# A change to a kernel

A Trainium2 kernel in raw Bass. Each change is traced through the code before it is run; then its result is given, and at the end why.

## The inputs

From the reference program:

~~~python
kernel_name = 'mk_gnn_preln_d4_gnn_r8_c46b52'
~~~

The reference program's inputs, by name, type and shape:

~~~text
x: float32 [12500, 64]
src: int32 [212500]
dst: int32 [212500]
edge_attr_16: float32 [212500, 16]
edge_attr_2: float32 [212500, 2]
edge_attr_32: float32 [212500, 32]
L0_gnn_weights: float32 [2, 25, 64, 64]
L0_gnn_roots: float32 [2, 64, 64]
L0_gnn_biases: float32 [2, 64]
L0_gnn_final_w: float32 [64, 192]
L0_gnn_final_b: float32 [64]
L2_gnn_mW1: float32 [160, 128]
L2_gnn_mb1: float32 [128]
L2_gnn_mW2: float32 [128, 64]
L2_gnn_mb2: float32 [64]
L2_gnn_uW1: float32 [128, 128]
L2_gnn_ub1: float32 [128]
L2_gnn_uW2: float32 [128, 64]
L2_gnn_ub2: float32 [64]
L3_gnn_W0: float32 [64, 144]
L3_gnn_b0: float32 [64]
L3_gnn_W1: float32 [64, 144]
L3_gnn_b1: float32 [64]
L3_gnn_W2: float32 [64, 144]
L3_gnn_b2: float32 [64]
L3_gnn_g0: float32 [64]
L3_gnn_be0: float32 [64]
L3_gnn_g1: float32 [64]
L3_gnn_be1: float32 [64]
~~~

## The kernel

This version passes the check below. Parts that the changes do not touch are left out, as marked.

~~~python
import concourse.bass as bass
from concourse import mybir
from contextlib import ExitStack
P = 128
F = 64
TILES = 15
CHUNKS = 3
NB_STEP = 9
CELLS = 16
CELL_W = 4 * F
CAT_E = 17
FEAT_E = 32
HID = 128
# ... lines 14 to 18 left out
AX = mybir.AxisListType
# ... lines 20 to 22 left out
        self.groups = -(-edges // (TILES * P))
        self.tiles = self.groups * TILES
        step = P * NB_STEP
        self.rows = -(-(nodes + 1 + P) // step) * step
        self.blocks = self.rows // P
        self.steps = self.blocks // NB_STEP
class Route:
    def __init__(self, name, groups, chunks, chunk_tiles, sem):
        self.name, self.fast = name, name == "fast"
        self.groups, self.chunks, self.chunk_tiles = groups, chunks, chunk_tiles
        self.oh_ready = sem("oh_ready")
        self.chunk_done = sem("chunk_done")
        self.win_staged = sem("win_staged")
        self.slots_staged = sem("slots_staged")
        self.scattered = sem("scattered")
        self.prod_ready = sem("prod_ready")
        self.ea_staged = sem("ea_staged")
        self.ea_scattered = sem("ea_scattered")
        self.oh_turned = sem("oh_turned")
        self.oht_ready = sem("oht_ready")
        self.hid_done = sem("hid_done")
        self.hid_added = sem("hid_added")
        self.hid_ready = sem("hid_ready")
        self.qidx_in = sem("qidx_in")
        self.q_in = sem("q_in")
        self.q_copied = sem("q_copied")
        self.row_staged = sem("row_staged")
        self.row_ready = sem("row_ready")
        self.idx_in = [sem(f"idx_in{c}") for c in range(chunks)]
        self.gathered = [sem(f"gathered{c}") for c in range(chunks)]
        self.ea_in = [sem(f"ea_in{c}") for c in range(chunks)]
        self.ef_in = [sem(f"ef_in{c}") for c in range(chunks)]
class Links:
    def __init__(self, dve, done, step, per_step):
        self.dve, self.done, self.base, self.per_step, self.n = dve, done, step * per_step, per_step, 0
    def __call__(self, instruction):
        self.n += 1
        instruction.then_inc(self.done, 1)
        self.dve.wait_ge(self.done, self.base + self.n)
    def end(self):
        assert self.n == self.per_step, (self.n, self.per_step)
def gnn_program(nc, z, t):
    with ExitStack() as ctx:
        def sb(name, shape, dt=F32):
            return ctx.enter_context(nc.sbuf_tensor(name, shape, dt))
        def dram(name, shape, dt=F32):
            return nc.dram_tensor(name, shape, dt).ap()
        ctx.enter_context(nc.allow_non_contiguous_dma(reason="columns of 128 indices"))
        named = {}
        def sem(name):
            if name not in named:
                named[name] = ctx.enter_context(nc.semaphore(name))
            return named[name]
        t_cell = dram("t_cell", (z.rows * CELLS, CELL_W))
        t_gcn = dram("t_gcn", (z.rows, F))
        t_p = dram("t_p", (z.rows, HID))
        t_q = dram("t_q", (z.rows, HID))
# ... lines 80 to 87 stand in the diff
                  ("sum", t_mp[1], F, dram("acc5", (z.rows, F))),
                  ("sum", t_mp[2], F, dram("acc6", (z.rows, F)))]
        X = sb("X", [P, z.blocks, F])
        H = sb("H", [P, z.blocks, F])
# ... lines 92 to 99 left out
        INVD = sb("INVD", [P, z.blocks])
        DINV = sb("DINV", [P, z.blocks])
# ... lines 102 to 106 left out
        IDENT = sb("IDENT", [P, P])
# ... lines 108 to 113 left out
        STAT = sb("STAT", [P, 4, F])
# ... lines 115 to 118 left out
        MWE = sb("MWE", [FEAT_E, HID])
# ... lines 120 to 122 left out
        UB1 = sb("UB1", [HID, 1])
        UW2 = sb("UW2", [HID, F])
        UB2 = sb("UB2", [P, F])
        WDS = sb("WDS", [2 * F, 3, F])
# ... lines 127 to 138 stand in the diff
        OHT = sb("OHT", [P, TILES // CHUNKS, P])
# ... lines 140 to 160 stand in the diff
        R0 = 3
        per_step = {"turned": (1, 2, 2, 1, 2, 2, 2, 2), "copied": (1, 2, 2, 1, 2, 2, 2, 2),
                    "stage0": (1, 1, 1, 1, 0, 1, 1, 1), "stage1": (0, 1, 1, 0, 1, 1, 1, 1),
# ... lines 164 to 167 left out
        fast = Route("fast", z.groups, CHUNKS, TILES // CHUNKS, sem)
# ... lines 169 to 174 left out
        def per_route(eng, flag, run):
            with eng.If(flag):
                run(fast)
            with eng.Else():
                run(slow)
        def over_groups(eng, route, body):
# ... lines 181 to 192 stand in the diff
            eng.wait_ge(flag_ready, 1)
            return eng.value_load(FLAG[0:1, 0:1], min_val=0, max_val=1)
        @block.sync
        def _(sp):
            loaded, zero_ready, zeroed = sem("loaded"), sem("zero_ready"), sem("zeroed")
# ... lines 198 to 216 left out
            for dst, src in todo:
                sp.dma_start(dst, src).then_inc(loaded, 16)
            sem_loaded_total[0] = 16 * len(todo)
            sp.wait_ge(zero_ready, 1)
            hold(sp)
            n = 0
            for acc, width in [(p[3], p[3].shape[1]) for p in passes] + [(acc_ea, CAT_E)]:
# ... lines 224 to 230 stand in the diff
            sp.dma_start(cell_idx, SLOTF[:, :].bitcast(I32)).then_inc(sem("cell_stored"), 16)
            sp.wait_ge(sem("edges_ready"), 1)
            hold(sp)
            sp.dma_start(X[:, :, :], t["x"].rearrange("(b p) f -> p b f", p=P)).then_inc(sem("x_in"), 16)
            sp.wait_ge(zeroed, 16 * n)
            hold(sp)
            sp.wait_ge(sem("cell_stored"), 16)
            hold(sp)
# ... lines 239 to 257 stand in the diff
                    hold(sp)
# ... lines 259 to 272 stand in the diff
                with sp.Fori(1, z.steps) as k:
                    body(k, False)
            def run_pass(n):
                kind, table, width, acc = passes[n]
                def run(r):
                    base = r.groups * n
                    def body(i, first):
                        for c in range(r.chunks):
                            at = i * (r.chunks * r.chunk_tiles) + c * r.chunk_tiles
                            if not first:
                                sp.wait_ge(r.gathered[c], 16 * r.chunk_tiles * (base + i))
                                hold(sp)
                            src = cell_idx if kind == "spline" else t["src"]
                            sp.dma_start(IDX[:, c, 0:r.chunk_tiles], src[:, bass.ds(at, r.chunk_tiles)]
                                         ).then_inc(r.idx_in[c], 16)
                            if n == 0 or kind == "mlp":
                                if not first:
                                    sp.wait_ge(r.chunk_done, r.chunks * (base + i - 1) + c + 1)
                                    hold(sp)
                            if n == 0:
                                sp.dma_start(EA[:, c, 0:r.chunk_tiles, :],
                                             t["ea17"][:, bass.ds(at, r.chunk_tiles), :]).then_inc(r.ea_in[c], 16)
                            if kind == "mlp":
                                sp.dma_start(EF[:, c, 0:r.chunk_tiles * P],
                                             t["ef"][:, bass.ds(at * P, r.chunk_tiles * P)]).then_inc(r.ef_in[c], 16)
                                if c == 0:
                                    if not first:
                                        sp.wait_ge(r.q_in, 16 * i)
                                        hold(sp)
                                    sp.dma_start(QIDX[:, :], SLOTI[:, bass.ds(i, 1)]).then_inc(r.qidx_in, 16)
# ... lines 303 to 305 left out
            end_phase("n0", [(sem("n0_cells_stored0"), z.steps * even), (sem("n0_cells_stored1"), z.steps * odd)],
# ... lines 307 to 318 left out
            end_phase("n1", [(sem("n1_cells_stored0"), z.steps * even), (sem("n1_cells_stored1"), z.steps * odd)],
# ... lines 320 to 328 left out
            def n2(k, first):
                load_sums("n2", passes[1][3], k, first)
                store_rows("n2", t_gcn, k, SQ[:, :, :], "rows")
            over_steps(n2)
            end_phase("n2", [(sem("n2_rows_stored"), 16 * z.steps)], z.steps)
            run_pass(2)
# ... lines 335 to 343 stand in the diff
            over_steps(n3)
            end_phase("n3", [(sem("n3_p_stored"), 16 * z.steps), (sem("n3_q_stored"), 16 * z.steps)], z.steps)
# ... lines 346 to 351 left out
            sp.dma_start(t_mp[0].rearrange("(b p) c -> p b c", p=P), H[:, :, :]).then_inc(sem("mp0_stored"), 16)
# ... lines 353 to 367 left out
            sp.dma_start(t["out"].rearrange("(b p) f -> p b f", p=P), X[:, :, :]).then_inc(sem("out_stored"), 16)
# ... lines 369 to 371 left out
        def _(pool):
            ints = sem("ints")
            nc.gpsimd.iota(INT[:, 0:P], pattern=[[1, P]], base=0, channel_multiplier=0).then_inc(ints, 1)
# ... lines 375 to 377 left out
            nc.gpsimd.iota(INT[:, 0:z.blocks], pattern=[[P, z.blocks]], base=0, channel_multiplier=1).then_inc(ints, 1)
# ... lines 379 to 381 left out
            def run_pass(n):
                kind, table, width, acc = passes[n]
                def run(r):
                    base = r.groups * n
                    ct = r.chunk_tiles
                    def scatter(j):
# ... lines 388 to 392 left out
                        to = bass.IndirectOffsetOnAxis(ap=SIDX[:, 0:1], axis=0)
# ... lines 394 to 398 left out
                    def body(i, first):
                        if kind == "mlp":
                            pool.wait_ge(r.qidx_in, 16 * (i + 1))
                            if not first:
                                pool.wait_ge(r.q_copied, i)
                            hold(pool)
                            nc.gpsimd.indirect_dma_start(QG[:, :], None, t_q, bass.IndirectOffsetOnAxis(
                                ap=QIDX[:, 0:1], axis=0)).then_inc(r.q_in, 16)
                        for c in range(r.chunks):
                            pool.wait_ge(r.idx_in[c], 16 * (base + i + 1))
                            if not first:
                                pool.wait_ge(r.chunk_done, r.chunks * (base + i - 1) + c + 1)
                            hold(pool)
                            for j in range(ct):
                                nc.gpsimd.indirect_dma_start(
                                    G[:, c, j * width:(j + 1) * width], None, table,
                                    bass.IndirectOffsetOnAxis(ap=IDX[:, c, j:j + 1], axis=0)
                                ).then_inc(r.gathered[c], 16)
                            if not first and c == min(1, r.chunks - 1):
                                scatter(i - 1)
                    over_groups(pool, r, body)
                    scatter(r.groups - 1)
                    pool.wait_ge(r.scattered, 16 * (base + r.groups))
                    if n == 0:
                        pool.wait_ge(r.ea_scattered, 16 * r.groups)
# ... lines 424 to 429 left out
        def _(pe):
# ... lines 431 to 438 left out
            def turn(ph, k, r, rounds, src, cols, rows=P):
                pe.wait_ge(sem(f"stage{r}"), since(ph, f"stage{r}") + k + 1)
                hold(pe)
                for b in range(NB_STEP):
                    last = nc.tensor.transpose(psT[0:cols, b * P:(b + 1) * P], src[:, b, 0:cols], IDENT[:, :])
                last.then_inc(sem("turned"), 1)
                pe.wait_ge(sem("copied"), since(ph, "copied") + rounds * k + r + 1)
            def cells(ph, k, first):
# ... lines 447 to 456 stand in the diff
            def products(ph, k, what, lhs, rhs, width, per_bank, at=R0):
                for b in range(NB_STEP):
                    col = (at + b // per_bank) * 512 + b % per_bank * width
                    for n, (lh, rh) in enumerate(zip(lhs, rhs)):
                        last = nc.tensor.matmul(PS[:, col:col + width], lh[:, b * P:(b + 1) * P], rh,
                                                start=(n == 0), stop=(n == len(lhs) - 1))
                last.then_inc(sem(f"{ph}_{what}"), 1)
            def over_steps(body):
                body(0, True)
                with pe.Fori(1, z.steps) as k:
                    body(k, False)
            def run_pass(n):
                kind, table, width, acc = passes[n]
                out_w = acc.shape[1]
# ... lines 471 to 500 stand in the diff
                                pe.wait_ge(r.ea_in[c], 16 * (i + 1))
                            if c == 0 and not first:
                                pe.wait_ge(r.win_staged, base + i)
                                if n == 0:
                                    pe.wait_ge(r.ea_staged, i)
                            if n == 0:
# ... lines 507 to 527 stand in the diff
                cells("n0", k, first)
            over_steps(n0)
            pe.wait_ge(phase_done, 1)
            run_pass(0)
            pe.wait_ge(pass_done, 1)
            pe.wait_ge(sem("wk1_in"), 16)
# ... lines 534 to 541 stand in the diff
            over_steps(n1)
            pe.wait_ge(phase_done, 2)
# ... lines 544 to 559 left out
            run_pass(3)
            pe.wait_ge(pass_done, 4)
# ... lines 562 to 568 stand in the diff
                turn("n4", k, 1, 2, ST, P)
                for j in range(NB_STEP // 3):
                    last = nc.tensor.matmul(bank(R0 + j, 3 * P), UW1[:, :], HT[:, j * 3 * P:(j + 1) * 3 * P],
                                            start=True, stop=True)
                last.then_inc(sem("n4_u_ps"), 1)
# ... lines 574 to 592 left out
        def _(act):
            copy = ACT.Copy
            def turned(ph, k, r, rounds, rows, to=HT):
                act.wait_ge(sem("turned"), since(ph, "turned") + rounds * k + r + 1)
                nc.scalar.activation(to[0:rows, :], psT[0:rows, :], copy).then_inc(sem("copied"), 1)
            def root(ph, k):
                act.wait_ge(sem("var"), since(ph, "var") + k + 1)
# ... lines 600 to 609 stand in the diff
                with act.Fori(1, z.steps) as k:
                    body(k, False)
            def run_pass(n):
                kind, table, width, acc = passes[n]
# ... lines 614 to 633 stand in the diff
                            if n == 0:
                                act.wait_ge(r.ea_scattered, 16 * i)
                        if n == 0:
# ... lines 637 to 643 stand in the diff
                root("n0", k)
                turned("n0", k, 0, 1, F)
                cells("n0", k)
# ... lines 647 to 651 left out
            nc.scalar.activation(DINV[:, :], INVD[:, :], ACT.Sqrt).then_inc(sem("invroot_ready"), 1)
# ... lines 653 to 667 left out
            act.wait_ge(pass_done, 3)
            def n3(k, first):
# ... lines 670 to 675 stand in the diff
                    last = nc.scalar.activation(TP[:, 2 * j:2 * j + m, :], src[:, :, 0:HID], copy)
                last.then_inc(sem("n3_p_ready"), 1)
                for j in range(-(-NB_STEP // 2)):
                    m = min(2, NB_STEP - 2 * j)
                    src = bank(R0 + j, m * 2 * HID).rearrange("p (b w) -> p b w", w=2 * HID)
                    last = nc.scalar.activation(TQ[:, 2 * j:2 * j + m, :], src[:, :, HID:2 * HID], copy)
                last.then_inc(sem("n3_q_ready"), 1)
# ... lines 683 to 686 left out
            def n4(k, first):
# ... lines 688 to 690 left out
                for j in range(NB_STEP // 3):
                    last = nc.scalar.activation(UT[:, j * 3 * P:(j + 1) * 3 * P], bank(R0 + j, 3 * P), ACT.Relu,
                                                bias=UB1[:, 0:1])
                last.then_inc(sem("n4_u_ready"), 1)
# ... lines 695 to 709 left out
        def _(dve):
# ... lines 711 to 713 left out
            def link(instruction):
                count[0] += 1
                instruction.then_inc(setup, 1)
                dve.wait_ge(setup, count[0])
            def bc(ap, shape):
                return ap.unsqueeze(2).to_broadcast(shape)
            v.memset(MW1[F:F + 1, 0:HID], 0.0).then_inc(sem("weights_zeroed"), 1)
# ... lines 721 to 727 stand in the diff
            link(v.tensor_scalar(MASK[:, :], MASK[:, :], float(z.nodes), None, ALU.is_lt))
            link(v.tensor_scalar(IDENT[:, :], IOTA[:, :], PIDX[:, 0:1], None, ALU.is_equal))
# ... lines 730 to 735 left out
            base = STAT[:, 0:4, :].rearrange("p a f -> p (a f)")[:, 0:z.groups]
# ... lines 737 to 745 left out
            v.tensor_tensor(SMALL[:, 0:1], SMALL[:, 1:2], SMALL[:, 2:3], ALU.add).then_inc(sem("misfits_ready"), 1)
# ... lines 747 to 774 left out
            NF = [P, NB_STEP, F]
# ... lines 776 to 779 left out
            def part(a, k):
                return a[:, bass.ds(k * NB_STEP, NB_STEP)]
            def norm(ph, k, link):
# ... lines 783 to 791 left out
                dve.wait_ge(sem("rstd"), since(ph, "rstd") + k + 1)
                link(v.tensor_scalar(XC[:, :, :], XC[:, :, :], 0.0, None, ALU.max))
# ... lines 794 to 804 stand in the diff
            def finish(ph):
                v.tensor_copy(SMALL[:, 3:4], PIDX[:, :]).then_inc(sem("dve"), 1)
            def run_pass(n):
                kind, table, width, acc = passes[n]
# ... lines 809 to 814 stand in the diff
                            shape = [P, ct, P]
                            if not first:
                                dve.wait_ge(r.chunk_done, r.chunks * (base + i - 1) + c + 1)
                            if r.fast:
                                of, slots = REL, IOTA[:, :]
                            else:
                                hold(dve)
                                v.tensor_copy(ROWS[:, :], SLOTF[:, bass.ds(i, 1)].to_broadcast([P, P])
                                              ).then_inc(r.row_staged, 1)
                                dve.wait_ge(r.row_ready, base + i + 1)
                                of, slots = DSTF, ROW
                            v.tensor_tensor(OH[:, c, 0:ct, :], bc(of[:, bass.ds(at, ct)], shape),
                                            slots.unsqueeze(1).to_broadcast(shape), ALU.is_equal).then_inc(r.oh_ready, 1)
                            if kind == "spline":
                                dve.wait_ge(r.gathered[c], 16 * ct * (base + i + 1))
# ... lines 830 to 840 stand in the diff
                            col = DSTF[:, bass.ds(i, 1)]
                            hold(dve)
                            v.tensor_copy(ROWS[:, :], col.to_broadcast([P, P])).then_inc(sem("tile_staged"), 1)
# ... lines 844 to 849 left out
                            link(v.scalar_tensor_tensor(out=SLOTF[:, bass.ds(i, 1)], in0=SMALL[:, 1:2],
                                                        scalar=SMALL[:, 0:1], in1=col, op0=ALU.mult, op1=ALU.add))
                            hold(dve)
# ... lines 853 to 858 stand in the diff
                norm("n0", k, link)
                stage("n0", k, 0, part(H, k))
                cells("n0", k)
# ... lines 862 to 878 left out
            dlink(v.scalar_tensor_tensor(out=DINV[:, :], in0=S17[:, :, 16], scalar=0.0, in1=DINV[:, :],
                                         op0=ALU.is_gt, op1=ALU.mult))
# ... lines 881 to 894 stand in the diff
                cells("n1", k)
# ... lines 896 to 898 left out
            dve.wait_ge(phase_done, 2)
# ... lines 900 to 906 stand in the diff
                dve.wait_ge(sem("n2_f_ps"), k + 1)
                f = PS[:, 6 * 512:6 * 512 + NB_STEP * F].rearrange("p (b w) -> p b w", w=F)
                link(v.tensor_tensor(part(X, k), part(X, k), f, ALU.add))
# ... lines 910 to 912 left out
                v.tensor_tensor(SQ[:, :, :], part(H, k), bc(part(DINV, k), NF), ALU.mult).then_inc(sem("n2_rows_ready"), 1)
# ... lines 914 to 918 left out
            dve.wait_ge(pass_done, 3)
# ... lines 920 to 926 stand in the diff
                if not first:
                    dve.wait_ge(sem("n3_q_stored"), 16 * k)
                stage("n3", k, 0, part(H, k))
# ... lines 930 to 935 left out
            def n4(k, first):
                link = Links(dve, sem("n4_link"), k, 13)
# ... lines 938 to 945 left out
                v.tensor_tensor(ST[:, :, F:2 * F], agg, XC[:, :, :], ALU.add).then_inc(sem("stage1"), 1)
# ... lines 947 to 954 left out
            for l in range(3):
# ... lines 956 to 959 left out
                def n5(k, first):
                    link = Links(dve, sem(f"{ph}_link"), k, 3 if l < 2 else 4)
# ... lines 962 to 968 stand in the diff
                    m = PS[:, R0 * 512:R0 * 512 + NB_STEP * F].rearrange("p (b w) -> p b w", w=F)
# ... lines 970 to 981 left out
                blink = Links(dve, sem(f"{ph}_bn"), 0, 13)
# ... lines 983 to 992 left out
                v.tensor_reduce(STAT[:, 0, :], D.rearrange(by_f), AX.X, ALU.add).then_inc(sem(f"{ph}_colsum"), 1)
# ... lines 994 to 1002 left out
                v.tensor_scalar(H[:, :, :], H[:, :, :], 0.0, None, ALU.max).then_inc(sem(f"{ph}_normed"), 1)
                blink.n = 13
sem_loaded_total = [0]
def kernel(**inputs):
# ... lines 1007 to 1039 left out
    t = {n: nc.dram_tensor(f"in_{n}", arrays[f"in_{n}"].shape, mybir.dt.from_np(arrays[f"in_{n}"].dtype),
                           kind="ExternalInput").ap() for n in w}
# ... lines 1042 to 1045 left out
~~~

## The check

Each version is built for the chip and then run in the instruction-level simulator with its race detector on. The run must end, and the outputs must be finite and agree with the reference within bounds. A version can fail by a data race, a semaphore race, a deadlock, NaN or inf, wrong values, a read of memory that it has not written, or a refusal by the build. The simulator fills memory that was never written with NaN and refuses most reads of bytes that still belong to an earlier tile. The race detector takes semaphore waits and drains, with what follows from them, as order. Queue order serves between TensorE's matmuls and transposes, except in the row-tile case below; on another engine it does not order a compute instruction's write after an earlier compute instruction's read, whatever the distance. It also counts as data races, when nothing orders them, two engines on one PSUM bank and 32-partition quadrant, reads included; two matmuls from different row tiles of one tiling mode into one bank and quadrant; and two Pool instructions in which different Q7 cores both read or both write the same 16 partitions, the cores being counted from each operand's start partition. A wait on an engine's compute instruction covers its earlier compute instructions. Most reads of SBUF or PSUM bytes last written under another tensor's name are refused, padding included.

## Change 1, to the kernel above

~~~diff
--- before.py
+++ after.py
@@ -80,8 +80,8 @@
         t_mp = [dram(f"t_mp{l}", (z.rows, F)) for l in range(3)]
         cell_idx = dram("cell_idx", (P, z.tiles), I32)
         acc_ea = dram("acc_ea", (z.rows, CAT_E))
-        passes = [("spline", t_cell, CELL_W, dram("acc0", (z.rows, F))),
-                  ("spline", t_cell, CELL_W, dram("acc1", (z.rows, F))),
+        passes = [("spline", t_cell, CELL_W, dram("acc0", (z.rows, CELL_W))),
+                  ("spline", t_cell, CELL_W, dram("acc1", (z.rows, CELL_W))),
                   ("sum", t_gcn, F, dram("acc2", (z.rows, F))),
                   ("mlp", t_p, HID, dram("acc3", (z.rows, HID))),
                   ("sum", t_mp[0], F, dram("acc4", (z.rows, F))),
@@ -127,12 +127,19 @@
         WE = sb("WE", [CAT_E, 3, F])
         GAM = sb("GAM", [P, 2, F])
         BET = sb("BET", [P, 2, F])
-        G = sb("G", [P, CHUNKS, TILES // CHUNKS * CELL_W])
-        OH = sb("OH", [P, CHUNKS, TILES // CHUNKS, P])
+        RING = sb("RING", [P, 2 * CELLS * CELL_W])
+        g_end = TILES * CELL_W
+        oh_end = g_end + TILES * P
+        hs_end = oh_end + TILES * HID
+        G = RING[:, 0:g_end].rearrange("p (c w) -> p c w", c=CHUNKS)
+        OH = RING[:, g_end:oh_end].rearrange("p (c j e) -> p c j e", c=CHUNKS, e=P)
+        HS = RING[:, oh_end:hs_end].rearrange("p (c j e) -> p c j e", c=CHUNKS, e=HID)
+        HSC = RING[:, oh_end:hs_end].rearrange("p (c w) -> p c w", c=CHUNKS)
+        XW = RING[:, :].rearrange("p (n c) -> p n c", n=2)
         IDX = sb("IDX", [P, CHUNKS, TILES // CHUNKS], I32)
         SIDX = sb("SIDX", [P, 1], I32)
         QIDX = sb("QIDX", [P, 1], I32)
-        STG = sb("STG", [P, HID])
+        STG = sb("STG", [P, CELL_W])
         STE = sb("STE", [P, CAT_E])
         EA = sb("EA", [P, CHUNKS, TILES // CHUNKS, CAT_E])
         EF = sb("EF", [FEAT_E, CHUNKS, TILES // CHUNKS * P])
@@ -140,21 +147,21 @@
         QG = sb("QG", [P, HID])
         QW = sb("QW", [P, HID])
         ROWS = sb("ROWS", [P, P])
-        HS = sb("HS", [P, CHUNKS, TILES // CHUNKS, HID])
         ST = sb("ST", [P, NB_STEP, P])
         HT = sb("HT", [P, NB_STEP * P])
-        AG = sb("AG", [P, NB_STEP, HID])
+        AG = sb("AG", [P, NB_STEP * CELL_W])
         XC = sb("XC", [P, NB_STEP, F])
         SQ = sb("SQ", [P, NB_STEP, F])
-        XW = sb("XW", [P, 2, 25 * F])
-        TP = AG
         TQ = ST
+        def sums(width):
+            return AG[:, 0:NB_STEP * width].rearrange("p (b c) -> p b c", c=width)
+        TP = sb("TP", [P, NB_STEP, HID])
         UT = sb("UT", [HID, NB_STEP * P])
         T17 = UT
         PS = ctx.enter_context(nc.psum_tensor("PS", [P, 8 * 512], F32))
         def bank(b, cols, rows=P):
             return PS[0:rows, b * 512:b * 512 + cols]
-        WIN, WINE, ROW = bank(0, HID), bank(1, CAT_E), bank(6, P)
+        WIN, WINE, ROW = bank(0, CELL_W), bank(1, CAT_E), bank(6, P)
         OT = bank(2, TILES // CHUNKS * P)
         HIDP = bank(4, TILES // CHUNKS * P)
         psT = bank(0, NB_STEP * P)
@@ -181,12 +188,18 @@
             body(0, True)
             with eng.Fori(1, route.groups) as i:
                 body(i, False)
+        def corner_pairs(v):
+            row = bank(R0 + v, 5 * F)
+            return bass.AP(row.tensor, row.offset, [row.ap[0], [F, 4], [1, 2 * F]])
+        def cell_half(b, v, bit):
+            cells = XW[:, b % 2, :].rearrange("p (v u c) -> p v u c", v=4, u=4)
+            return cells[:, v, :, bit * 2 * F:(bit + 1) * 2 * F]
         def free_cells(eng, ph, k, b):
             mine = (NB_STEP + 1) // 2 if b % 2 == 0 else NB_STEP // 2
             before = k * mine + b // 2
             if isinstance(before, int) and before == 0:
                 return
-            eng.wait_ge(sem(f"{ph}_cells_stored{b % 2}"), before * 8 * 16)
+            eng.wait_ge(sem(f"{ph}_cells_stored{b % 2}"), before * 16)
         def hold(eng):
             eng.sem_inc(turn, 1)
         def load_flag(eng):
@@ -224,7 +237,7 @@
                 rows = acc.rearrange("(k p b) c -> p k (b c)", p=P, b=NB_STEP)
                 with sp.Fori(0, z.steps) as k:
                     sp.dma_start(rows[:, bass.ds(k, 1), :].rearrange("p k c -> p (k c)"),
-                                 AG[:, :, :].rearrange("p b c -> p (b c)")[:, 0:NB_STEP * width]).then_inc(zeroed, 16)
+                                 AG[:, 0:NB_STEP * width]).then_inc(zeroed, 16)
                 n += z.steps
             sp.wait_ge(sem("cell_ready"), 1)
             hold(sp)
@@ -239,19 +252,13 @@
             flag = load_flag(sp)
             def store_cells(ph, k, first):
                 for b in range(NB_STEP):
-                    sp.wait_ge(sem(f"{ph}_xw_act"), k * 3 * NB_STEP + 3 * (b + 1))
+                    sp.wait_ge(sem(f"{ph}_xw_act"), 4 * (k * NB_STEP + b + 1))
                     hold(sp)
-                    sp.wait_ge(sem(f"{ph}_xw_dve"), k * 2 * NB_STEP + 2 * (b + 1))
+                    sp.wait_ge(sem(f"{ph}_xw_dve"), 4 * (k * NB_STEP + b + 1))
                     hold(sp)
-                    rows = t_cell.rearrange("(n p v u) c -> n p v u c", p=P, v=4, u=4)
-                    to = rows[bass.ds(k * NB_STEP + b, 1)].rearrange("n p v u c -> (n p) v u c")
-                    w = XW[:, b % 2, :].rearrange("p (v u f) -> p v u f", v=5, u=5)
-                    for bit in range(2):
-                        for v in range(4):
-                            src = XW[:, b % 2, (v + bit) * 5 * F:(v + bit + 1) * 5 * F]
-                            pairs = bass.AP(src.tensor, src.offset, [src.ap[0], [F, 4], [1, 2 * F]])
-                            sp.dma_start(to[:, v, :, bit * 2 * F:(bit + 1) * 2 * F], pairs
-                                         ).then_inc(sem(f"{ph}_cells_stored{b % 2}"), 16)
+                    rows = t_cell.rearrange("(n p u) c -> n p (u c)", p=P, u=CELLS)
+                    sp.dma_start(rows[bass.ds(k * NB_STEP + b, 1)].rearrange("n p c -> (n p) c"), XW[:, b % 2, :]
+                                 ).then_inc(sem(f"{ph}_cells_stored{b % 2}"), 16)
             def end_phase(ph, stores, dve_steps):
                 for s, v in stores:
                     sp.wait_ge(s, v)
@@ -259,14 +266,14 @@
                 sp.wait_ge(sem("dve"), since(ph, "dve") + dve_steps)
                 hold(sp)
                 sp.sem_inc(phase_done, 1)
-            even, odd = (NB_STEP + 1) // 2 * 8 * 16, NB_STEP // 2 * 8 * 16
+            even, odd = (NB_STEP + 1) // 2 * 16, NB_STEP // 2 * 16
             def load_sums(ph, acc, k, first):
                 if not first:
                     sp.wait_ge(sem("sums_used"), since(ph, "sums_used") + k)
                     hold(sp)
                 width = acc.shape[1]
                 rows = acc.rearrange("(b p) c -> p b c", p=P)
-                sp.dma_start(AG[:, :, 0:width] if width < HID else AG[:, :, :],
+                sp.dma_start(sums(width),
                              rows[:, bass.ds(k * NB_STEP, NB_STEP), :]).then_inc(sem("sums_in"), 16)
             def over_steps(body):
                 body(0, True)
@@ -335,9 +342,6 @@
             sp.wait_ge(pass_done, 3)
             hold(sp)
             def n3(k, first):
-                if not first:
-                    sp.wait_ge(sem("n3_p_stored"), 16 * k)
-                    hold(sp)
                 load_sums("n3", passes[2][3], k, first)
                 store_rows("n3", t_p, k, TP[:, :, :], "p")
                 store_rows("n3", t_q, k, TQ[:, :, :], "q")
@@ -447,10 +451,10 @@
                 for b in range(NB_STEP):
                     for v in range(5):
                         if not (first and b == 0):
-                            if v % 2 == 0:
-                                pe.wait_ge(sem(f"{ph}_xw_act"), k * 3 * NB_STEP + 3 * (b - 1) + v // 2 + 1)
-                            else:
-                                pe.wait_ge(sem(f"{ph}_xw_dve"), k * 2 * NB_STEP + 2 * (b - 1) + v // 2 + 1)
+                            if v < 4:
+                                pe.wait_ge(sem(f"{ph}_xw_act"), 4 * (k * NB_STEP + b - 1) + v + 1)
+                            if v > 0:
+                                pe.wait_ge(sem(f"{ph}_xw_dve"), 4 * (k * NB_STEP + b - 1) + v)
                         nc.tensor.matmul(bank(R0 + v, 5 * F), HT[0:F, b * P:(b + 1) * P],
                                          WK[:, v * 5 * F:(v + 1) * 5 * F], start=True, stop=True
                                          ).then_inc(sem(f"{ph}_xw_ps"), 1)
@@ -471,30 +475,23 @@
                 def run(r):
                     base = r.groups * n
                     ct = r.chunk_tiles
+                    def row(i):
+                        if not r.fast:
+                            pe.wait_ge(r.row_staged, base + i + 1)
+                            nc.tensor.matmul(ROW, ROWS[:, :], IDENT[:, :], start=True, stop=True
+                                             ).then_inc(r.row_ready, 1)
+                    def sum_chunk(c, src, w):
+                        for j in range(ct):
+                            last = nc.tensor.matmul(WIN[:, 0:out_w], OH[:, c, j, :], src[:, c, j * w:(j + 1) * w],
+                                                    start=(c == 0 and j == 0),
+                                                    stop=(c == r.chunks - 1 and j == ct - 1))
+                        last.then_inc(r.chunk_done, 1)
                     def body(i, first):
                         for c in range(r.chunks):
-                            if not r.fast:
-                                pe.wait_ge(r.row_staged, base + i + 1)
-                                nc.tensor.matmul(ROW, ROWS[:, :], IDENT[:, :], start=True, stop=True
-                                                 ).then_inc(r.row_ready, 1)
+                            row(i)
                             pe.wait_ge(r.oh_ready, r.chunks * (base + i) + c + 1)
-                            if kind == "mlp":
-                                for j in range(ct):
-                                    last = nc.tensor.transpose(OT[:, j * P:(j + 1) * P], OH[:, c, j, :], IDENT[:, :])
-                                last.then_inc(r.oh_turned, 1)
-                                pe.wait_ge(r.ef_in[c], 16 * (i + 1))
-                                if c == 0:
-                                    pe.wait_ge(r.q_copied, i + 1)
-                                pe.wait_ge(r.oht_ready, r.chunks * i + c + 1)
-                                for j in range(ct):
-                                    nc.tensor.matmul(HIDP[:, j * HID:(j + 1) * HID], EF[:, c, j * P:(j + 1) * P],
-                                                     MWE[:, :], start=True, stop=False)
-                                    last = nc.tensor.matmul(HIDP[:, j * HID:(j + 1) * HID], OHT[:, j, :],
-                                                            QW[:, :], start=False, stop=True)
-                                last.then_inc(r.hid_done, 1)
-                                pe.wait_ge(r.hid_ready, r.chunks * i + c + 1)
-                            elif kind == "spline":
-                                pe.wait_ge(r.prod_ready, r.chunks * (r.groups * n + i) + c + 1)
+                            if kind == "spline":
+                                pe.wait_ge(r.prod_ready, r.chunks * (base + i) + c + 1)
                             else:
                                 pe.wait_ge(r.gathered[c], 16 * ct * (base + i + 1))
                             if n == 0:
@@ -507,21 +504,48 @@
                                 for j in range(ct):
                                     nc.tensor.matmul(WINE, OH[:, c, j, :], EA[:, c, j, :],
                                                      start=(c == 0 and j == 0), stop=(c == r.chunks - 1 and j == ct - 1))
-                            parts = 4 if kind == "spline" else 1
+                            sum_chunk(c, G, width)
+                    def sum_hidden(i, c):
+                        pe.wait_ge(r.hid_ready, r.chunks * i + c + 1)
+                        if c == 0:
+                            pe.wait_ge(r.win_staged, base + i)
+                        sum_chunk(c, HSC, HID)
+                    def mlp_body(i, first):
+                        for c in range(r.chunks):
+                            row(i)
+                            pe.wait_ge(r.oh_ready, r.chunks * (base + i) + c + 1)
                             for j in range(ct):
-                                for s in range(parts):
-                                    rhs = (HS[:, c, j, :] if kind == "mlp"
-                                           else G[:, c, j * width + s * F:j * width + (s + 1) * F])
-                                    last = nc.tensor.matmul(
-                                        WIN[:, 0:out_w], OH[:, c, j, :], rhs, start=(c == 0 and j == 0 and s == 0),
-                                        stop=(c == r.chunks - 1 and j == ct - 1 and s == parts - 1))
-                            last.then_inc(r.chunk_done, 1)
+                                last = nc.tensor.transpose(OT[:, j * P:(j + 1) * P], OH[:, c, j, :], IDENT[:, :])
+                            last.then_inc(r.oh_turned, 1)
+                            pe.wait_ge(r.ef_in[c], 16 * (i + 1))
+                            if c == 0:
+                                pe.wait_ge(r.q_copied, i + 1)
+                            if not (first and c == 0):
+                                pe.wait_ge(r.hid_added, r.chunks * i + c)
+                            pe.wait_ge(r.oht_ready, r.chunks * i + c + 1)
+                            for j in range(ct):
+                                nc.tensor.matmul(HIDP[:, j * HID:(j + 1) * HID], EF[:, c, j * P:(j + 1) * P],
+                                                 MWE[:, :], start=True, stop=False)
+                                last = nc.tensor.matmul(HIDP[:, j * HID:(j + 1) * HID], OHT[:, j, :],
+                                                        QW[:, :], start=False, stop=True)
+                            last.then_inc(r.hid_done, 1)
+                            if not r.fast:
+                                sum_hidden(i, c)
+                            elif c > 0:
+                                sum_hidden(i, c - 1)
+                            elif not first:
+                                sum_hidden(i - 1, r.chunks - 1)
                     if n == 0 and not r.fast:
                         with pe.Fori(0, z.tiles) as i:
                             pe.wait_ge(sem("tile_staged"), i + 1)
                             nc.tensor.matmul(ROW, ROWS[:, :], IDENT[:, :], start=True, stop=True
                                              ).then_inc(sem("tile_row"), 1)
-                    over_groups(pe, r, body)
+                    if kind == "mlp":
+                        over_groups(pe, r, mlp_body)
+                        if r.fast:
+                            sum_hidden(r.groups - 1, r.chunks - 1)
+                    else:
+                        over_groups(pe, r, body)
                 per_route(pe, flag, run)
             def n0(k, first):
                 turn("n0", k, 0, 1, ST, F)
@@ -534,8 +558,8 @@
             def n1(k, first):
                 turn("n1", k, 0, 2, ST, F)
                 if not first:
-                    pe.wait_ge(sem("n1_xw_act"), k * 3 * NB_STEP)
-                    pe.wait_ge(sem("n1_xw_dve"), k * 2 * NB_STEP)
+                    pe.wait_ge(sem("n1_xw_act"), k * 4 * NB_STEP)
+                    pe.wait_ge(sem("n1_xw_dve"), k * 4 * NB_STEP)
                 products("n1", k, "rf_ps", [HT[0:F + 1, :]], [RFW[0][:, :]], 2 * F, 4)
                 turn("n1", k, 1, 2, ST, F)
                 cells("n1", k, first)
@@ -562,7 +586,7 @@
             def n4(k, first):
                 pe.wait_ge(sem("sums_in"), since("n4", "sums_in") + 16 * (k + 1))
                 for b in range(NB_STEP):
-                    last = nc.tensor.transpose(psT[:, b * P:(b + 1) * P], AG[:, b, :], IDENT[:, :])
+                    last = nc.tensor.transpose(psT[:, b * P:(b + 1) * P], sums(HID)[:, b, :], IDENT[:, :])
                 last.then_inc(sem("turned"), 1)
                 pe.wait_ge(sem("copied"), since("n4", "copied") + 2 * k + 1)
                 products("n4", k, "agg_ps", [HT[:, :]], [MW2[:, :]], F, 8)
@@ -600,10 +624,10 @@
                 nc.scalar.activation(TINY[:, 3, :], TINY[:, 2, :], ACT.Sqrt).then_inc(sem("rstd"), 1)
             def cells(ph, k):
                 for b in range(NB_STEP):
-                    for v in range(0, 5, 2):
+                    free_cells(act, ph, k, b)
+                    for v in range(4):
                         act.wait_ge(sem(f"{ph}_xw_ps"), k * 5 * NB_STEP + 5 * b + v + 1)
-                        free_cells(act, ph, k, b)
-                        nc.scalar.activation(XW[:, b % 2, v * 5 * F:(v + 1) * 5 * F], bank(R0 + v, 5 * F), copy
+                        nc.scalar.activation(cell_half(b, v, 0), corner_pairs(v), copy
                                              ).then_inc(sem(f"{ph}_xw_act"), 1)
             def over_steps(body):
                 body(0, True)
@@ -614,20 +638,7 @@
                 out_w = acc.shape[1]
                 def run(r):
                     base = r.groups * n
-                    def body(i, first):
-                        if kind == "mlp":
-                            act.wait_ge(r.q_in, 16 * (i + 1))
-                            if not first:
-                                act.wait_ge(r.hid_done, r.chunks * i)
-                            nc.scalar.activation(QW[:, :], QG[:, :], copy).then_inc(r.q_copied, 1)
-                            for c in range(r.chunks):
-                                act.wait_ge(r.oh_turned, r.chunks * i + c + 1)
-                                nc.scalar.activation(OHT[:, 0:r.chunk_tiles, :],
-                                                     OT.rearrange("p (j e) -> p j e", e=P)[:, 0:r.chunk_tiles, :],
-                                                     copy).then_inc(r.oht_ready, 1)
-                                act.wait_ge(r.hid_added, r.chunks * i + c + 1)
-                                nc.scalar.activation(HS[:, c, 0:r.chunk_tiles, :], HS[:, c, 0:r.chunk_tiles, :],
-                                                     ACT.Relu).then_inc(r.hid_ready, 1)
+                    def stage_window(i, first):
                         act.wait_ge(r.chunk_done, r.chunks * (base + i + 1))
                         if not first:
                             act.wait_ge(r.scattered, 16 * (base + i))
@@ -637,7 +648,29 @@
                             nc.scalar.activation(STE[:, :], WINE, copy).then_inc(r.ea_staged, 1)
                         nc.scalar.activation(STG[:, 0:out_w], WIN[:, 0:out_w], copy).then_inc(r.win_staged, 1)
                         nc.scalar.activation(SIDX[:, :], SLOTI[:, bass.ds(i, 1)], copy).then_inc(r.slots_staged, 1)
-                    over_groups(act, r, body)
+                    def mlp_body(i, first):
+                        act.wait_ge(r.q_in, 16 * (i + 1))
+                        if not first:
+                            act.wait_ge(r.hid_done, r.chunks * i)
+                        nc.scalar.activation(QW[:, :], QG[:, :], copy).then_inc(r.q_copied, 1)
+                        for c in range(r.chunks):
+                            act.wait_ge(r.oh_turned, r.chunks * i + c + 1)
+                            nc.scalar.activation(OHT[:, 0:r.chunk_tiles, :],
+                                                 OT.rearrange("p (j e) -> p j e", e=P)[:, 0:r.chunk_tiles, :],
+                                                 copy).then_inc(r.oht_ready, 1)
+                            act.wait_ge(r.hid_added, r.chunks * i + c + 1)
+                            nc.scalar.activation(HS[:, c, 0:r.chunk_tiles, :], HS[:, c, 0:r.chunk_tiles, :],
+                                                 ACT.Relu).then_inc(r.hid_ready, 1)
+                            if c == 0 and r.fast and not first:
+                                stage_window(i - 1, False)
+                        if not r.fast:
+                            stage_window(i, first)
+                    if kind == "mlp":
+                        over_groups(act, r, mlp_body)
+                        if r.fast:
+                            stage_window(r.groups - 1, False)
+                    else:
+                        over_groups(act, r, stage_window)
                 per_route(act, flag, run)
             flag = load_flag(act)
             def n0(k, first):
@@ -670,6 +703,8 @@
                 root("n3", k)
                 turned("n3", k, 0, 1, F)
                 act.wait_ge(sem("n3_pq_ps"), k + 1)
+                if not first:
+                    act.wait_ge(sem("n3_p_stored"), 16 * k)
                 for j in range(-(-NB_STEP // 2)):
                     m = min(2, NB_STEP - 2 * j)
                     src = bank(R0 + j, m * 2 * HID).rearrange("p (b w) -> p b w", w=2 * HID)
@@ -721,7 +756,7 @@
             v.memset(RFW[1][F:F + 1, F:2 * F], 0.0).then_inc(sem("weights_zeroed"), 1)
             link(v.memset(ONES[:, :], 1.0))
             link(v.memset(HT[F:F + 1, :], 1.0))
-            v.memset(AG[:, :, :], 0.0).then_inc(sem("zero_ready"), 1)
+            v.memset(AG[:, :], 0.0).then_inc(sem("zero_ready"), 1)
             dve.wait_ge(sem("iota_ready"), 1)
             link(v.tensor_copy(PIDX[:, :], MASK[:, 0:1]))
             link(v.tensor_scalar(TRASH[:, :], PIDX[:, :], float(z.nodes + 1), None, ALU.add))
@@ -794,11 +829,10 @@
                 link(v.tensor_tensor(part(H, k), XC[:, :, :], bc(TINY[:, 3, :], NF), ALU.mult))
             def cells(ph, k):
                 for b in range(NB_STEP):
-                    for q in range(1, 5, 2):
+                    free_cells(dve, ph, k, b)
+                    for q in range(1, 5):
                         dve.wait_ge(sem(f"{ph}_xw_ps"), k * 5 * NB_STEP + 5 * b + q + 1)
-                        free_cells(dve, ph, k, b)
-                        v.tensor_copy(XW[:, b % 2, q * 5 * F:(q + 1) * 5 * F], bank(R0 + q, 5 * F)
-                                      ).then_inc(sem(f"{ph}_xw_dve"), 1)
+                        v.tensor_copy(cell_half(b, q - 1, 1), corner_pairs(q)).then_inc(sem(f"{ph}_xw_dve"), 1)
             def stage(ph, k, r, src, to=None):
                 hold(dve)
                 v.tensor_copy(ST[:, :, 0:F] if to is None else to, src).then_inc(sem(f"stage{r}"), 1)
@@ -809,6 +843,11 @@
                 def run(r):
                     base = r.groups * n
                     ct = r.chunk_tiles
+                    def add_rows(i, c):
+                        dve.wait_ge(r.gathered[c], 16 * ct * (base + i + 1))
+                        dve.wait_ge(r.hid_done, r.chunks * i + c + 1)
+                        v.tensor_tensor(HSC[:, c, 0:ct * HID], HIDP[:, 0:ct * HID],
+                                        G[:, c, 0:ct * HID], ALU.add).then_inc(r.hid_added, 1)
                     def body(i, first):
                         for c in range(r.chunks):
                             at = i * (r.chunks * ct) + c * ct
@@ -830,11 +869,12 @@
                                 g = G[:, c, 0:ct * CELL_W].rearrange("p (a f) -> p a f", f=F)
                                 w = COEF[:, bass.ds(at * 4, ct * 4)]
                                 v.tensor_tensor(g, g, bc(w, [P, ct * 4, F]), ALU.mult).then_inc(r.prod_ready, 1)
-                            if kind == "mlp":
-                                dve.wait_ge(r.gathered[c], 16 * ct * (base + i + 1))
-                                dve.wait_ge(r.hid_done, r.chunks * i + c + 1)
-                                v.tensor_tensor(HS[:, c, 0:ct, :].rearrange("p j h -> p (j h)"), HIDP[:, 0:ct * HID],
-                                                G[:, c, 0:ct * HID], ALU.add).then_inc(r.hid_added, 1)
+                            if kind == "mlp" and not r.fast:
+                                add_rows(i, c)
+                            elif kind == "mlp" and c > 0:
+                                add_rows(i, c - 1)
+                            elif kind == "mlp" and not first:
+                                add_rows(i - 1, r.chunks - 1)
                     if n == 0 and not r.fast:
                         with dve.Fori(0, z.tiles) as i:
                             link = Links(dve, sem("slots_dve"), i, 7)
@@ -853,6 +893,8 @@
                             link(v.tensor_copy(SLOTI[:, bass.ds(i, 1)], SLOTF[:, bass.ds(i, 1)]))
                             link.end()
                     over_groups(dve, r, body)
+                    if kind == "mlp" and r.fast:
+                        add_rows(r.groups - 1, r.chunks - 1)
                 per_route(dve, flag, run)
             def n0(k, first):
                 link = Links(dve, sem("n0_link"), k, 8)
@@ -881,14 +923,16 @@
             def spline_out(ph, k, link, h_stage):
                 stage(ph, k, 0, part(H, k))
                 dve.wait_ge(sem("sums_in"), since(ph, "sums_in") + 16 * (k + 1))
-                link(v.tensor_tensor(XC[:, :, :], AG[:, :, 0:F], bc(part(INVD, k), NF), ALU.mult))
+                parts = AG[:, :].rearrange("p (b s f) -> p b f s", s=4, f=F)
+                link(v.tensor_reduce(XC[:, :, :], parts, AX.X, ALU.add))
+                link(v.tensor_tensor(XC[:, :, :], XC[:, :, :], bc(part(INVD, k), NF), ALU.mult))
                 dve.wait_ge(sem(f"{ph}_rf_ps"), k + 1)
                 rf = PS[:, R0 * 512:R0 * 512 + NB_STEP * 2 * F].rearrange("p (b w) -> p b w", w=2 * F)
                 link(v.tensor_tensor(XC[:, :, :], XC[:, :, :], rf[:, :, 0:F], ALU.add))
                 link(v.tensor_scalar(part(H, k), XC[:, :, :], 0.0, None, ALU.max))
                 link(v.tensor_tensor(part(X, k), part(X, k), rf[:, :, F:2 * F], ALU.add))
             def n1(k, first):
-                link = Links(dve, sem("n1_link"), k, 4)
+                link = Links(dve, sem("n1_link"), k, 5)
                 spline_out("n1", k, link, True)
                 v.tensor_copy(SMALL[:, 3:4], PIDX[:, :]).then_inc(sem("sums_used"), 1)
                 stage("n1", k, 1, part(H, k))
@@ -900,7 +944,7 @@
             run_pass(1)
             dve.wait_ge(pass_done, 2)
             def n2(k, first):
-                link = Links(dve, sem("n2_link"), k, 13)
+                link = Links(dve, sem("n2_link"), k, 14)
                 spline_out("n2", k, link, False)
                 v.tensor_copy(SMALL[:, 3:4], PIDX[:, :]).then_inc(sem("sums_used"), 1)
                 stage("n2", k, 1, part(H, k))
@@ -920,7 +964,7 @@
             def n3(k, first):
                 link = Links(dve, sem("n3_link"), k, 10)
                 dve.wait_ge(sem("sums_in"), since("n3", "sums_in") + 16 * (k + 1))
-                link(v.tensor_tensor(XC[:, :, :], AG[:, :, 0:F], bc(part(DINV, k), NF), ALU.mult))
+                link(v.tensor_tensor(XC[:, :, :], sums(F), bc(part(DINV, k), NF), ALU.mult))
                 link(v.tensor_tensor(part(X, k), part(X, k), XC[:, :, :], ALU.add))
                 v.tensor_copy(SMALL[:, 3:4], PIDX[:, :]).then_inc(sem("sums_used"), 1)
                 norm("n3", k, link)
@@ -962,7 +1006,7 @@
                     link(v.tensor_scalar(TINY[:, 4, :], part(S17, k)[:, :, 16], 1.0, None, ALU.add))
                     link(v.tensor_tensor(ST[:, :, 0:F], part(H, k), bc(TINY[:, 4, :], NF), ALU.mult))
                     dve.wait_ge(sem("sums_in"), since(ph, "sums_in") + 16 * (k + 1))
-                    v.tensor_tensor(ST[:, :, F:2 * F], part(H, k), AG[:, :, 0:F], ALU.add).then_inc(sem("stage0"), 1)
+                    v.tensor_tensor(ST[:, :, F:2 * F], part(H, k), sums(F), ALU.add).then_inc(sem("stage0"), 1)
                     v.tensor_copy(SMALL[:, 3:4], PIDX[:, :]).then_inc(sem("sums_used"), 1)
                     v.tensor_scalar(XC[:, :, 0:CAT_E], part(S17, k), 1.0, None, ALU.add).then_inc(sem("stage1"), 1)
                     dve.wait_ge(sem(f"{ph}_m_ps"), k + 1)
~~~

### Trace

1. Hunks in order.
- Accumulators acc0 and acc1 widen from 64 to 256 columns.
- RING [P, 8192] replaces G, OH, HS and XW, which become views. STG widens to 256.
- AG is flat [P, 9*256], `sums(width)` views it, TP is its own tensor, and WIN takes 256 columns of bank 0.
- `corner_pairs`, `cell_half` and `free_cells` are new or altered; cells_stored counts 16 per block.
- The zeroing DMA and `store_cells` (one DMA per block) change, as do `even`/`odd` and `load_sums`; the SP wait on n3_p_stored goes.
- PE cells get new xw_act/xw_dve counts. PE passes get `sum_chunk`, `sum_hidden` and a delayed `mlp_body`.
- ACT cells copy banks R0..R0+3. ACT gets `stage_window`, `mlp_body` and the n3_p_stored wait.
- DVE cells copy banks R0+1..R0+4. DVE gets `add_rows`, a `tensor_reduce` in `spline_out`, and link counts 5 and 14.

2. RING bounds. g_end = 15*256 = 3840, oh_end = 3840+1920 = 5760, hs_end = 7680, against 2*16*256 = 8192. All views fit, and all bytes carry one tensor name. Space: G, OH, HS and XW took 15360+7680+7680+12800 = 43520 bytes per partition; RING takes 32768. AG grows by 4608, TP adds 4608, STG adds 512. The total falls by 1024 bytes.

3. Does XW collide with G or OH across phases? `end_phase("n0", ...)` waits for z.steps*even and z.steps*odd before `sp.sem_inc(phase_done, 1)`. DVE shows `dve.wait_ge(phase_done, 2)` before pass 1; its wait before pass 0 lies in lines left out. For blocks, even = 5*16 and odd = 4*16, matching one 16-count DMA per block.

4. Stores on one semaphore. Block b=2 has before = 1, so ACT and DVE wait for cells_stored0 at 16 before rewriting slot 0. SP issues the store of b=2 only after both have copied. At k=1, b=0, before = 5 and the wait is 80. One DMA per parity is in flight, so the counts cannot mix.

5. Cell geometry. `corner_pairs(v)` reads [F,4],[1,2F] inside 320 columns: the last index is 3*64+128 = 320. `cell_half(b, v, bit)` writes [4, 128] at bit*128 of the 256-wide cell. ACT puts bank v into bit 0 and DVE puts bank q into bit 1 of row q-1, so the eight old DMAs are reproduced in value.

6. PE reuse of banks R0..R0+4. For b=1, v=2 it waits xw_act >= 4*0+3 and xw_dve >= 4*0+2. ACT's third copy is bank 2 and DVE's second is q=2. v=0 waits on ACT only and v=4 waits xw_dve >= 4 only. Each bank's readers finish before its rewrite.

7. Are the two readers of one bank ordered with each other? ACT: `for v in range(4): act.wait_ge(sem(f"{ph}_xw_ps"), k * 5 * NB_STEP + 5 * b + v + 1)`, then `nc.scalar.activation(cell_half(b, v, 0), corner_pairs(v), copy`. DVE: `for q in range(1, 5)`, the same wait with q, then `v.tensor_copy(cell_half(b, q - 1, 1), corner_pairs(q))`.
At k=0, b=0, v=q=1, both wait for xw_ps >= 2 and both read bank 4 on all 128 partitions. Before, ACT held banks 3, 5, 7 and DVE banks 4, 6. Now banks 4, 5 and 6 have both readers.

8. Could another line order that pair? `free_cells(act, ...)` and `free_cells(dve, ...)` return at once for k=0, b=0; later they refer only to block b-2. xw_act is waited on by PE and SP, xw_dve likewise; neither ACT nor DVE waits on the other's. PE's waits for block b concern copies of b-1. ACT's copy of v=1 follows v=0 on its own queue, which says nothing about DVE. The pair stays unordered on every block. The Trainium skill's page "PSUM — Partial Sum Buffer" counts two engines on one bank and quadrant as a collision, ScalarE read with VectorE read included; the detector counts it too. This is a finding: a data race in n0, the first phase with cells.

9. The pipelined mlp pass, checked for a deadlock (fast, chunks 3). DVE in body i: OH(i,0), add_rows(i-1,2), OH(i,1), add_rows(i,0), OH(i,2), add_rows(i,1). OH(i,2) waits chunk_done 3(base+i), produced by sum_hidden(i-1,2) in PE body i, c=0. That needs hid_added 3i, which DVE gave at c=0, and oht_ready 3i+1. ACT reaches that after hid_ready(i-1,2). No cycle appears.
At i=1, stage_window(0) follows hid_ready(1,0) and brings win_staged to base+1, which sum_hidden(1,0) awaits. Pool's scatter(0) after the c=1 gathers follows it. After the loop add_rows, hid_ready, sum_hidden and stage_window for the last group close the chain.

10. Hazards there. HIDP (banks 4, 5) is rewritten only after `pe.wait_ge(r.hid_added, r.chunks * i + c)`. OHT is rewritten after hid_added of the previous chunk, or hid_done 3i at c=0. HS(i,c) is rewritten after a chunk_done wait that covers (i-1,c): add_rows(i,0) follows the wait for 3(base+i-1)+2. These hold.

11. Remaining places. `spline_out` has one more link, so 4 becomes 5 and 13 becomes 14. The reduce reads [P, 9, 64, 4] over s and sums four quarters, legal on SBUF for VectorE. TP separate from AG lets the n3_p_stored wait move to ACT, before the TP write. WIN of 256 fp32 columns is 1 KiB of bank 0, within one matmul. Every mark of AG is zeroed by `v.memset(AG[:, :], 0.0)`.

12. Weighing. Arithmetic, space and the mlp pipeline look sound. The one fault is step 7's: ACT and DVE read banks 4, 5 and 6 with no order between them, on every schedule, early in n0. The detector is expected to report it before any output is compared.

Verdict before the run: it fails with a data race (chance of passing: 4 in 100).

### Result

The version failed with a data race.

~~~text
PsumBankConflict: PSUM bank conflict (core 0): Activation READ(PS) and the earlier DVE READ(PS) both use PSUM bank 4, partitions 0-31, and nothing orders them: the earlier instruction is DVE instruction #52 and engine Activation is only synchronized with DVE instructions through #51.
Prior Instruction I-6183 : DVE TensorCopy wait:S[n0_xw_ps]>=2 out=[dt.float32@RING_set+128:[[8192, 128], [256, 4], [1, 128]]] in=[dt.float32@PS_set+2048:[[4096, 128], [64, 4], [1, 128]]]  update:S[n0_xw_dve]++1
Current Instruction I-4865 : ACT Activation wait:S[n0_xw_ps]>=2 out=[dt.float32@RING_set+1024:[[8192, 128], [256, 4], [1, 128]]] in=[dt.float32@PS_set+2048:[[4096, 128], [64, 4], [1, 128]], 0, 1, 0] func=ActivationFunctionType.Copy  update:S[n0_xw_act]++1
~~~

## Trying a fix

Step 7 found it: DVE instruction #52 (q=1) and the Activation (v=1) both read bank 4 at `n0_xw_ps` >= 2, unordered. A repair must order the paired reads of banks 4, 5 and 6. DVE can wait for ACT's copy of that bank, keeping both halves split.

~~~diff
--- before.py
+++ after.py
@@ -833,4 +833,6 @@
                     for q in range(1, 5):
                         dve.wait_ge(sem(f"{ph}_xw_ps"), k * 5 * NB_STEP + 5 * b + q + 1)
+                        if q < 4:
+                            dve.wait_ge(sem(f"{ph}_xw_act"), 4 * (k * NB_STEP + b) + q + 1)
                         v.tensor_copy(cell_half(b, q - 1, 1), corner_pairs(q)).then_inc(sem(f"{ph}_xw_dve"), 1)
             def stage(ph, k, r, src, to=None):
~~~

ACT's copy of bank v raises `xw_act` to 4*(k*9+b)+v+1, so DVE reads banks 4, 5 and 6 only after ACT. PE already waits for both copies before each rewrite. ACT waits on DVE only through stores of block b-2, so no cycle forms. n0 and n1 share the cure. The remaining risk is a later fault in the mlp pipeline or at left-out lines, where RING's reuse by DVE before pass 0 likely has a phase wait. Chance of passing: 82 in 100.

The patched version passed the check.

The pass confirms that ordering the paired reads in n0 and n1 cures the fault in the simulator; the patched version was not run on a chip. It gives up simultaneous same-bank copies and keeps the split. The forecast's "ACT waits on DVE only through stores of block b-2" is false: ACT also waits through PE's xw_dve waits, and at k=1, b=0 the awaited store is block 8's, the preceding one. "A repair must order the paired reads" is too strong: one reader per bank serves too. RING's phase wait was a guess at left-out lines.

## Why change 1 failed

The rule is the check's own: two engines on one PSUM bank and 32-partition quadrant, reads included, must be ordered. The earlier kernel was protected by giving each bank one reader, ACT banks 3, 5, 7 and DVE banks 4, 6.

A chip could be affected as well, where the two reads overlap in time: the Trainium skill's page "PSUM — Partial Sum Buffer" reports ScalarE-read with VectorE-read on one bank and quadrant raising `PSUM_COLLISION`, with mostly wrong data.

The trace in hindsight. Steps 7 and 8 decided it: the pair, the shared wait and the missing cross-wait hold.

Step 8's "later they refer only to block b-2" fails across steps: at k=1, b=0, `free_cells` waits for block 8 of k=0, the preceding block; at b=1 it waits for block 7, three back. Neither orders the current block's pair.

Step 5 has a small false number, "the last index is 3*64+128 = 320". The last index read is 319; 320 is the exclusive end, so the access stays inside the 320 columns. Step 6's "ACT's third copy is bank 2" holds only for the index v = 2: the PSUM bank is R0 + 2 = 5, and the conclusion is unaffected.

Step 3 leans on left-out lines for DVE's wait before pass 0. The patched version keeps the RING views, the delayed mlp pass and the moved n3_p_stored wait, and passes: the check found no fault in them together, though no run tested any of them alone.

To carry over. When a change lets two engines access the same PSUM bank and 32-partition quadrant, even at different columns, list the banks each engine reads or writes and look for what orders the two accesses: shared reads of one bank and quadrant need order as much as writes do.
